# A change to a kernel

A Trainium2 kernel in raw Bass. Each change is traced through the code before it is run; then its result is given, and at the end why.

## The inputs

The reference program's inputs, by name, type and shape:

~~~text
x: float32 [2, 1024, 256]
ctx_1024: float32 [2, 77, 256]
g_xattn: float32 [2]
g_ffn: float32 [2]
L0_xattn_W: float32 [256, 256]
L0_xattn_b: float32 [256]
L0_ffn_ln1_g: float32 [256]
L0_ffn_ln1_b: float32 [256]
L0_ffn_w1: float32 [1024, 256]
L0_ffn_b1: float32 [1024]
L0_ffn_ln2_g: float32 [1024]
L0_ffn_ln2_b: float32 [1024]
L0_ffn_w2: float32 [256, 1024]
L0_ffn_b2: float32 [256]
L1_xattn_Wk1: float32 [256, 256]
L1_xattn_Wq1: float32 [256, 256]
L1_xattn_Wv1: float32 [256, 256]
L1_xattn_Wk2: float32 [256, 256]
L1_xattn_Wq2: float32 [256, 256]
L1_xattn_Wv2: float32 [256, 256]
L1_xattn_W1: float32 [256, 256]
L1_xattn_b1: float32 [256]
L1_xattn_W2: float32 [256, 256]
L1_xattn_b2: float32 [256]
L1_xattn_gamma: float32 [256]
L1_xattn_beta: float32 [256]
L1_ffn_Wg: float32 [256, 8]
L1_ffn_bg: float32 [8]
L1_ffn_W1: float32 [8, 256, 1024]
L1_ffn_b1: float32 [8, 1024]
L1_ffn_W2: float32 [8, 1024, 256]
L1_ffn_b2: float32 [8, 256]
~~~

## The kernel

This version passes the check below. Parts that the changes do not touch are left out, as marked.

~~~python
from contextlib import ExitStack
import concourse.bass as bass
from concourse import mybir
F32 = mybir.dt.float32
BF16 = mybir.dt.bfloat16
I32 = mybir.dt.int32
U32 = mybir.dt.uint32
ALU = mybir.AluOpType
ACT = mybir.ActivationFunctionType
X = mybir.AxisListType.X
P = 128
MAGIC = 1.5 * 2.0 ** 23
# ... lines 13 to 20 left out
):
    B, S, D = x.shape
    C = ctx_in.shape[1]
    H = w1.shape[0]
    E = Wg.shape[1]
    DC, HC = D // P, H // P
    NT = B * S // P
    TB = S // P
    G = 4
    GB = TB // G
# ... lines 31 to 37 left out
    assert D == 256 and S == 1024 and H == 1024 and TILES % U == 0 and TB == GB * G
    EW = 2 * DC * H + 2 * HC * D
    BLK = 1024
    EBLK = EW // 2 // BLK
    BITS = 3
    assert E <= 1 << BITS
    EARLY = 5
# ... lines 45 to 49 left out
    with ExitStack() as stack:
        def sem(name):
            return stack.enter_context(nc.semaphore(name))
# ... lines 53 to 55 left out
        def bank(k):
            return ps[:, k, :]
# ... lines 58 to 71 left out
        logits = keep("logits", [P, NT, E])
        Wg_s = keep("Wg_s", [P, DC, E])
        bg_s = keep("bg_s", [P, E])
        e2b_s = keep("e2b_s", [E, D])
        zero_col = keep("zero_col", [P, 1])
        def expert_w1(e, part):
            return EWS[:, e, part * DC * H:(part + 1) * DC * H].rearrange("p (c h) -> p c h", c=DC)
        def expert_w2(e):
            return EWS[:, e, 2 * DC * H:EW].rearrange("p (m a d) -> p m a d", m=HC, a=2)
        def block_parts(e, k):
# ... lines 82 to 84 left out
            return tuple(expert_w2(e)[:, m:m + HC // 2, part, :] for part in range(2))
# ... lines 86 to 181 left out
        first_v, then_v, nT_v, n_v, QmT_v, P_v, PT_v = carve(
            [GB * DC * G * P, GB * DC * G * P, DC * S, TB * D, DC * S, S, S])
        assert 2 * GB * DC * G * P >= 4 * H and 2 * GB * DC * G * P + DC * S + TB * D <= NG * G * D + NG * DC * G * P
        assert 2 * GB * DC * G * P <= EW // 2
        nT = nT_v.rearrange("p (c s) -> p c s", c=DC)
        QmT = QmT_v.rearrange("p (c s) -> p c s", c=DC)
        n3 = n_v.rearrange("p (t d) -> p t d", t=TB)
# ... lines 189 to 195 left out
        VP = sb3o("VP", [P, TB, DV])
        acc = sb3o("acc", [P, B, GB, G, D])
        s2raw = sb3o("s2raw", [P, B, GB, G, C])
        negmax = sb3o("negmax", [P, TB])
        rowsum = sb3o("rowsum", [P, TB])
        rowinv = sb3o("rowinv", [P, TB])
# ... lines 202 to 259 left out
        both = EWS[:, 0:2, :].rearrange("p e n -> p (e n)").bitcast(F32).rearrange(
            "p (t k d) -> p t k d", t=NT, k=K)
        stage_done, waited_alone = sem("stage_done"), sem("waited_alone")
        in_x = [sem(f"in_x{g}") for g in range(NG)]
        in_first, in_w12, in_w, in_gates = sem("in_first"), sem("in_w12"), sem("in_w"), sem("in_gates")
        in_vec, in_vec2, in_late = sem("in_vec"), sem("in_vec2"), sem("in_late")
        block_in = [sem("block_in0"), sem("block_in1")]
        block_high, block_split = sem("block_high"), sem("block_split")
        const_made, gates_made = sem("const_made"), sem("gates_made")
        su_psum, su_copied, su_abs, su_scale, su_rounded, su_tern = (sem(n) for n in (
            "su_psum", "su_copied", "su_abs", "su_scale", "su_rounded", "su_tern"))
        a_moments, a_rstd, a_h, a_hT = (sem(n) for n in ("a_moments", "a_rstd", "a_h", "a_hT"))
        a_shifted, a_probs, a_pT, a_total, a_relu, a_centred = (sem(n) for n in (
# ... lines 273 to 279 stand in the diff
            "f_scaled", "f_q", "f_qT_psum", "f_qT", "f_y"))
        c_moments, c_rstd, c_n, c_nT_psum, c_nT = (sem(n) for n in (
            "c_moments", "c_rstd", "c_n", "c_nT_psum", "c_nT"))
        c_qm_psum, c_qm, c_vp_psum, c_vp = (sem(n) for n in ("c_qm_psum", "c_qm", "c_vp_psum", "c_vp"))
        c_scores, c_max, c_exp, c_pT_psum, c_pT, c_att, c_acc = (sem(n) for n in (
            "c_scores", "c_max", "c_exp", "c_pT_psum", "c_pT", "c_att", "c_acc"))
        d_moments = [sem(f"d_moments{g}") for g in range(GB)]
        d_rstd = [sem(f"d_rstd{g}") for g in range(GB)]
        d_shift, d_exp, d_pT, d_norm2, d_nT, d_bias = (sem(n) for n in (
# ... lines 289 to 297 stand in the diff
        m_rows = [sem(f"m_rows{u}") for u in range(U)]
        m_out = [sem(f"m_out{u}") for u in range(U)]
# ... lines 300 to 306 stand in the diff
            eng.wait_ge(s, n)
            eng.sem_inc(waited_alone, 1)
        def stage_end(eng, n):
            eng.drain().then_inc(stage_done, 1)
            wait_alone(eng, stage_done, 5 * n)
        END_1, END_2, END_3, END_5 = 1, 2, 3, 4
        class Ring:
            def __init__(self, name, first, size, steps, groups):
                self.first, self.size, self.steps, self.groups = first, size, steps, groups
                self.full = [sem(f"{name}_full{k}") for k in range(size)]
                self.read = [sem(f"{name}_read{k}") for k in range(size)]
            def use(self, turn, g, what, half=0):
                use = turn * self.groups * sum(size for _, size in self.steps)
                for name, size in self.steps:
                    if name == what:
                        return use + g * size + half
                    use += self.groups * size
            def bank(self, *which):
                return bank(self.first + self.use(*which) % self.size)
            def wait(self, eng, *which):
                n = self.use(*which)
                eng.wait_ge(self.full[n % self.size], n // self.size + 1)
            def free(self, *which):
                return self.read[self.use(*which) % self.size]
            def fill(self, eng, *which):
                n = self.use(*which)
                if n >= self.size:
# ... lines 334 to 341 stand in the diff
            return ap.unsqueeze(1).to_broadcast([P, G, ap.shape[-1]])
        B2_BANKS = (4, 6, 0, 4)
        LATE = (E - 1 - EARLY) * EBLK
        SU_TRANSPOSED = {1: "W", 5: "Wq1", 6: "Wk1", 7: "Wq2", 8: "Wv1"}
        block = stack.enter_context(nc.Block())
        @block.sync
        def _(sp):
            def vec(dst, src, s):
                sp.dma_start(dst, src.partition_broadcast(P)).then_inc(s, 16)
            def mat(dst, src, s):
                sp.dma_start(dst, src.rearrange("(c p) n -> p c n", p=P)).then_inc(s, 16)
            def group_in(g):
                sp.dma_start(res[:, G * g:G * (g + 1), :], x_tiles[:, G * g:G * (g + 1), :]).then_inc(in_x[g], 16)
# ... lines 355 to 367 left out
            for name, src in (("Wq1", Wq1), ("Wk1", Wk1), ("Wq2", Wq2), ("Wv1", Wv1), ("Wk2", Wk2), ("Wv2", Wv2)):
                mat(raw[name], src, in_w)
# ... lines 370 to 374 left out
            for dst, src in ((F1_s, F1), (F2_s, F2), (Wg_s, Wg)):
                mat(dst[:], src, in_late)
            sp.dma_start(e2b_s[:], e2b).then_inc(in_late, 16)
            for dst, src in ((f2b_s, f2b), (gamma_s, gamma), (beta_s, beta), (bg_s, bg)):
                vec(dst[:], src, in_late)
# ... lines 380 to 409 left out
            def store_split(b, g):
                sp.wait_ge(d_lo, GB * b + g + 1)
                sp.dma_start(split_rows[(TB * b + G * g) * P:(TB * b + G * (g + 1)) * P, :].rearrange(
# ... lines 413 to 431 left out
            for n in range(NT // Z):
                sp.dma_start(both[:, Z * n:Z * (n + 1), :, :].rearrange("p j k d -> p j (k d)"),
                             choice_rows[n * Z * P * K:(n + 1) * Z * P * K, :].rearrange(
                                 "(j p k) d -> p j (k d)", p=P, k=K)).then_inc(z_in[n], 16)
            for n in range(NT // Z):
                sp.wait_ge(z_sum, n + 1)
                sp.dma_start(out_tiles[:, Z * n:Z * (n + 1), :], res[:, Z * n:Z * (n + 1), :]).then_inc(z_out, 16)
            sp.wait_ge(z_out, 16 * (NT // Z))
        @block.gpsimd
        def _(pool):
# ... lines 442 to 449 left out
            pool.affine_select(out=ident[:], in_=ident[:], compare_op=ALU.not_equal, fill=1.0,
                               base=0, pattern=[[-1, P]], channel_multiplier=1)
            pool.affine_select(out=ident16[:], in_=ident16[:], compare_op=ALU.not_equal, fill=1.0,
                               base=0, pattern=[[-1, P]], channel_multiplier=1)
            pool.affine_select(out=causal[:], in_=causal[:], compare_op=ALU.is_ge, fill=MASKED,
# ... lines 455 to 467 left out
            def a_add_b2(g):
                pool.wait_ge(a_centred, g + 1)
                r = res[:, G * g:G * (g + 1), :]
                pool.tensor_tensor(r, r, rows4(b2_s[:]), ALU.add).then_inc(a_b2, 1)
# ... lines 472 to 518 left out
            def split_late(first, end):
                for at in range(first, end):
                    n = EARLY + at // EBLK
                    split_block(n, ORDER[n], at % EBLK)
            def d_rsqrt(b, g, n):
                pool.wait_ge(d_moments[g], 4 * b + n + 1)
                rsqrt(rstd[:, GB + g, :], moments[:, GB + g, :, 1], 1.0, L1_EPS if n < 3 else LN_EPS,
                      minus_half[:], d_rstd[g])
            def add_bias(b, g):
                pool.wait_ge(d_nT, GB * b + g + 1)
                a = acc[:, b, g, :, :]
                pool.tensor_tensor(a, a, rows4(f2b_s[:]), ALU.add).then_inc(d_bias, 1)
            for b in range(B + 1):
                if 0 < b < B:
                    for g in range(GB):
                        c_rsqrt(b, g)
                if b == 0:
# ... lines 536 to 560 stand in the diff
            pool.iota(iota_e[:], pattern=[[1, E]], base=0, channel_multiplier=0,
                      allow_small_or_imprecise_dtypes=True)
            pool.iota(iota_p[:], pattern=[[1, P]], base=0, channel_multiplier=0,
                      allow_small_or_imprecise_dtypes=True)
            pool.iota(iota_j[:], pattern=[[1, TILES]], base=0, channel_multiplier=0,
                      allow_small_or_imprecise_dtypes=True)
            pool.iota(code_in[:], pattern=[[0, NT], [1, K]], base=1, channel_multiplier=K,
                      allow_small_or_imprecise_dtypes=True)
            pool.iota(code_tile[:], pattern=[[K * P, NT], [0, K]], base=0, channel_multiplier=0,
                      allow_small_or_imprecise_dtypes=True)
            pool.iota(pad_row[:], pattern=[[0, 1]], base=SLOTS + 1, channel_multiplier=1,
                      allow_small_or_imprecise_dtypes=True)
            pool.drain()
            pool.affine_select(out=strictly_lower[:], in_=strictly_lower[:], compare_op=ALU.is_gt, fill=0.0,
                               base=0, pattern=[[1, P]], channel_multiplier=-1)
            pool.drain().then_inc(r_const, 1)
# ... lines 577 to 606 left out
        def _(act):
# ... lines 608 to 622 left out
            def su_copy(n):
# ... lines 624 to 627 left out
                elif n in SU_TRANSPOSED:
                    act.activation(raw[SU_TRANSPOSED[n] + "T"].rearrange("p c d -> p (c d)"), at, ACT.Copy)
                elif n == 14:
# ... lines 631 to 634 left out
                elif n < 17:
# ... lines 636 to 640 left out
            def a_copy(g, what, dst, n, done):
                for c in range(n):
                    a_ring.wait(act, 0, g, what, c)
                    src = a_ring.bank(0, g, what, c)[0:dst(c).shape[0], :]
                    act.activation(dst(c), src.bitcast(BF16) if what == "qT" else src, ACT.Copy
                                   ).then_inc(a_ring.free(0, g, what, c), 1)
# ... lines 647 to 666 left out
            for g in range(NG):
                a_copy(g, "pT", lambda c: probsT[:, g, :], 1, a_pT)
            for n in range(7, 11):
                su_copy(n)
            for g in range(NG):
                act.wait_ge(a_total, g + 1)
                for h in range(2):
                    a_ring.wait(act, 0, g, "att", h)
                    for j in (2 * h, 2 * h + 1):
                        last = act.activation(h1[:, g, j, :],
                                              a_ring.bank(0, g, "att", h)[:, (j % 2) * D:(j % 2 + 1) * D],
                                              ACT.Relu, scale=total[:, g, j:j + 1])
                    last.then_inc(a_ring.free(0, g, "att", h), 1)
# ... lines 680 to 694 left out
            act.wait_ge(a_inverseT_psum, 1)
# ... lines 696 to 716 left out
            def c_copy_nT(b, g):
                act.wait_ge(c_nT_psum, GB * b + g + 1)
                for c in range(DC):
                    last = act.activation(nT[:, c, g * 512:(g + 1) * 512], bank(DC * g + c), ACT.Copy)
# ... lines 721 to 741 left out
            def c_copy_vp(b, i):
                act.wait_ge(c_vp_psum, TB * b + i + 1)
                act.activation(VP[:, i, :], bank((8 + i) % 5)[:, 0:DV], ACT.Copy).then_inc(c_vp, 1)
            def c_tile(b, i):
                L = (i + 1) * P
                act.wait_ge(c_max, TB * b + i + 1)
                if i:
                    act.wait_ge(c_pT_psum, TB * b + i)
                act.activation(Pr[:, 0:L], ps[:, 0:2, :].rearrange("p a n -> p (a n)")[:, 0:L], ACT.Exp,
                               bias=negmax[:, i:i + 1], accum_out=rowsum[:, i:i + 1]).then_inc(c_exp, 1)
                act.wait_ge(c_pT_psum, TB * b + i + 1)
                act.activation(PT[:, 0:L], ps[:, 2:4, :].rearrange("p a n -> p (a n)")[:, 0:L],
                               ACT.Copy).then_inc(c_pT, 1)
            def d_exponential(b, g):
                act.wait_ge(d_shift, GB * b + g + 1)
# ... lines 757 to 767 stand in the diff
            def d_copy_nT(b, g):
                d_copy(b, g, "nT", lambda c: ffT[:, g, c, :], DC, d_nT)
            def d_copy_pre(b, g):
                if b:
                    act.wait_ge(d_stored, 16 * GB * b)
                d_copy(b, g, "pre", lambda c: preT[:, g, c, :], DC, d_pre, bias=f1b_s)
            def d_copy_n4T(b, g):
                d_copy(b, g, "n4T", lambda c: ffT[:, g, c, :], DC, d_n4T)
            def d_relu_norm3(b, g):
                act.wait_ge(d_norm3, GB * b + g + 1)
                act.activation(acc[:, b, g, :, :], acc[:, b, g, :, :], ACT.Relu).then_inc(d_relu, 1)
            def d_high(b, g):
                act.wait_ge(d_n4, GB * b + g + 1)
                act.activation(split3[:, g, :, 0:D], acc[:, b, g, :, :], ACT.Copy).then_inc(d_hi, 1)
            for b in range(B):
                y = b - 1
                if y >= 0:
                    d_exponential(y, 0)
# ... lines 786 to 788 left out
                if y >= 0:
                    d_exponential(y, 1)
                    d_copy_pT(y, 0)
                c_copy_qm(b, 0)
                c_copy_qm(b, 1)
                if y >= 0:
                    d_copy_pT(y, 1)
                c_copy_qm(b, 2)
                c_copy_qm(b, 3)
                for i in range(TB):
                    c_copy_vp(b, i)
                for i in range(TB):
# ... lines 801 to 805 left out
                    if i < 2:
                        d_copy_nT(y, i)
                    elif i == 2:
                        d_copy_pre(y, 0)
                    elif i == 3:
                        d_copy_pre(y, 1)
                    elif i == 5:
                        d_relu_norm3(y, 0)
                    elif i == 6:
                        d_relu_norm3(y, 1)
                    elif i == 7:
                        d_high(y, 0)
                        d_high(y, 1)
                if y >= 0:
                    d_copy_n4T(y, 0)
                    d_copy_n4T(y, 1)
            def high_late(first, end):
# ... lines 823 to 836 stand in the diff
            act.wait_ge(r_cT_psum, 1)
            for n in range(NT // 4):
                last = act.activation(combineT[:, 4 * n:4 * n + 4, :].rearrange("e t p -> e (t p)"),
                                      ps[0:E, 4 + n, :], ACT.Copy)
            last.then_inc(r_cT, 1)
            for k in range(EBLK):
                high_block(E - 1, ORDER[E - 1], k)
            def hidden(j, v, e):
                act.wait_ge(m_hid_psum, j + 1)
                for m in range(HC):
                    last = act.activation(hid[:, v, m * P:(m + 1) * P],
                                          bank(2 + 2 * v + m // 4)[:, (m % 4) * P:(m % 4 + 1) * P],
                                          ACT.Gelu_apprx_tanh, bias=expert_b1[:, bass.ds(e * HC + m, 1)])
# ... lines 850 to 852 left out
            act.wait_ge(r_expert, 1)
# ... lines 854 to 860 left out
        def _(dve):
# ... lines 862 to 887 left out
            for g in range(NG):
                a_ring.wait(dve, 0, g, "scores")
# ... lines 890 to 894 left out
                dve.sem_inc(a_ring.free(0, g, "scores"), 1)
# ... lines 896 to 947 left out
            dve.tensor_tensor(inverse_parts[:, :, :, 2], cols(rest, 3), inverse_parts[:, :, :, 1], ALU.subtract
                              ).then_inc(a_inverse, 1)
# ... lines 950 to 986 left out
            def c_moments_of(b, g):
                group_moments(lambda j: res[:, TB * b + G * g + j, :], g, c_moments)
            def c_normalise(b, g):
                dve.wait_ge(c_rstd, GB * b + g + 1)
                normalise(lambda j: n3[:, G * g + j, :], lambda j: res[:, TB * b + G * g + j, :], g)
# ... lines 992 to 1011 left out
            def c_attended(b, i):
                g, j = i // G, i % G
                dve.wait_ge(c_att, TB * b + i + 1)
# ... lines 1015 to 1019 left out
                dve.tensor_scalar(s2raw[:, b, g, j, :], o[:, D:DV], rowinv[:, i:i + 1], None, ALU.mult
                                  ).then_inc(c_acc, 1)
            def c_tile(b, i):
                L = (i + 1) * P
                dve.wait_ge(c_scores, TB * b + i + 1)
# ... lines 1025 to 1028 left out
            def d_shift_scores(b, g):
                dve.drain()
                dve.tensor_reduce(top3[:, g, :], s2raw[:, b, g, :, :], X, ALU.max)
                dve.drain()
                dve.tensor_tensor(s2raw[:, b, g, :, :], s2raw[:, b, g, :, :], cols(top3[:, g, :], C),
                                  ALU.subtract).then_inc(d_shift, 1)
            def norm_start(b, g):
                group_moments(lambda j: acc[:, b, g, j, :], GB + g, d_moments[g])
                for j in range(G):
                    a = acc[:, b, g, j, :]
                    dve.scalar_tensor_tensor(a, a, moments[:, GB + g, j, 0:1], gamma_s[:],
                                             ALU.subtract, ALU.mult)
            def norm_end(b, g, n):
                dve.drain()
                dve.wait_ge(d_rstd[g], 4 * b + n + 1)
                for j in range(G):
                    a = acc[:, b, g, j, :]
# ... lines 1046 to 1053 stand in the diff
                dve.drain()
                dve.reciprocal(total3[:, g, :], total3[:, g, :])
                dve.drain()
                for h, at, read in halves(b, g, "att"):
                    for j in (2 * h, 2 * h + 1):
                        a = acc[:, b, g, j, :]
                        last = dve.scalar_tensor_tensor(a, at[:, (j % 2) * D:(j % 2 + 1) * D],
                                                        total3[:, g, j:j + 1], a, ALU.mult, ALU.add)
                    last.then_inc(read, 1)
                dve.drain()
            def d_norm1_to_norm2(b, g):
                norm_end(b, g, 0)
                d_attended(b, g)
                norm_start(b, g)
            def d_end_norm2(b, g):
                norm_end(b, g, 1)
                dve.drain().then_inc(d_norm2, 1)
            def d_leaky_relu(b, g):
                dve.wait_ge(d_pre, GB * b + g + 1)
                dve.scalar_tensor_tensor(ffT[:, g, :, :], preT[:, g, :, :], 0.2, preT[:, g, :, :],
                                         ALU.mult, ALU.max).then_inc(d_hT, 1)
            def d_fed_forward(b, g):
                dve.wait_ge(d_bias, GB * b + g + 1)
                for h, at, read in halves(b, g, "ff"):
                    a = acc[:, b, g, 2 * h:2 * h + 2, :].rearrange("p j d -> p (j d)")
                    dve.tensor_tensor(a, at, a, ALU.add).then_inc(read, 1)
                dve.drain()
                norm_start(b, g)
            def d_end_norm3(b, g):
                norm_end(b, g, 2)
                dve.drain().then_inc(d_norm3, 1)
            def d_to_stream(b, g):
                r = res[:, TB * b + G * g:TB * b + G * (g + 1), :]
                dve.wait_ge(d_relu, GB * b + g + 1)
                dve.scalar_tensor_tensor(r, acc[:, b, g, :, :], gates[:, 1:2], r, ALU.mult, ALU.add)
                dve.drain()
                group_moments(lambda j: res[:, TB * b + G * g + j, :], GB + g, d_moments[g])
            def d_norm4(b, g):
                dve.wait_ge(d_rstd[g], 4 * b + 4)
                normalise(lambda j: acc[:, b, g, j, :], lambda j: res[:, TB * b + G * g + j, :], GB + g)
                dve.drain().then_inc(d_n4, 1)
            def d_low(b, g):
                dve.wait_ge(d_hi, GB * b + g + 1)
# ... lines 1097 to 1107 stand in the diff
                    c_moments_of(b, 0)
                    c_moments_of(b, 1)
                if y >= 0:
                    d_shift_scores(y, 0)
                if b:
                    c_normalise(b, 0)
                    c_normalise(b, 1)
                if y >= 0:
                    d_shift_scores(y, 1)
                    norm_start(y, 0)
                    norm_start(y, 1)
                    d_norm1_to_norm2(y, 0)
                    d_norm1_to_norm2(y, 1)
                for i in range(TB):
# ... lines 1122 to 1124 left out
                    if i < 2:
                        d_end_norm2(y, i)
                    elif i == 3:
                        d_leaky_relu(y, 0)
                    elif i == 4:
                        d_leaky_relu(y, 1)
                        d_fed_forward(y, 0)
                    elif i == 5:
                        d_fed_forward(y, 1)
                        d_end_norm3(y, 0)
                    elif i == 6:
                        d_end_norm3(y, 1)
                        d_to_stream(y, 0)
                        d_to_stream(y, 1)
                    elif i == 7:
                        d_norm4(y, 0)
                        d_norm4(y, 1)
                c_attended(b, TB - 1)
                if y >= 0:
                    d_low(y, 0)
# ... lines 1145 to 1158 stand in the diff
            dve.tensor_tensor(pe_exp[:], logits[:], cols(gsum[:], E), ALU.subtract).then_inc(r_shift, 1)
            dve.wait_ge(r_exp, 1)
            dve.tensor_reduce(gsum[:], pe_exp[:], X, ALU.add)
            for t in range(NT):
                dve.max(gtop[:, t, :], pe_exp[:, t, :])
            dve.drain()
            for t in range(NT):
                dve.max_index(gidx[:, t, :], gtop[:, t, :], pe_exp[:, t, :])
            dve.tensor_reduce(denom[:], gtop[:, :, 0:K], X, ALU.add)
            dve.drain()
            dve.scalar_tensor_tensor(denom[:], gsum[:], 1e-8, denom[:], ALU.mult, ALU.add)
            dve.tensor_copy(gidx_f[:], gidx[:, :, 0:K])
            dve.drain()
            dve.reciprocal(denom[:], denom[:])
            dve.wait_ge(r_const, 1)
# ... lines 1174 to 1177 left out
            dve.tensor_tensor(count[:], onehot[:, :, 0, :], onehot[:, :, 1, :], ALU.add).then_inc(r_count, 1)
# ... lines 1179 to 1185 left out
            dve.wait_ge(r_prefix, 1)
# ... lines 1187 to 1220 left out
            dve.drain().then_inc(r_expert, 1)
# ... lines 1222 to 1237 left out
            for a, part in enumerate((code_in, code_tile)):
                dve.tensor_tensor(coded[:, :, a, :], hot_hi[:], cols(part[:].rearrange("p t k -> p (t k)"), TILES),
                                  ALU.mult)
            lo_flat = place_lo[:].rearrange("p t k -> p (t k)")
            for q in range(NTK // 8):
                if q >= 2:
                    dve.wait_ge(r_hot_used, q - 1)
                dve.tensor_tensor(hot_lo[:, q % 2, :, :], iota_p[:].unsqueeze(1).to_broadcast([P, 8, P]),
                                  cols(lo_flat[:, 8 * q:8 * q + 8], P), ALU.is_equal).then_inc(r_hot, 1)
            dve.wait_ge(r_code, 1)
# ... lines 1248 to 1329 left out
            for n in range(NT // Z):
                dve.wait_ge(z_in[n], 16)
                for k in range(K):
                    for t in range(Z * n, Z * (n + 1)):
# ... lines 1334 to 1338 left out
        def _(pe):
# ... lines 1340 to 1349 left out
            def su_step(n):
# ... lines 1351 to 1353 left out
                elif n == 14:
                    pe.wait_ge(su_copied, 14)
                elif n > 2:
# ... lines 1357 to 1362 left out
                elif n in SU_TRANSPOSED:
# ... lines 1364 to 1367 left out
                elif n == 2:
# ... lines 1369 to 1371 left out
                elif n == 3:
# ... lines 1373 to 1376 left out
                elif n == 4:
                    pe.wait_ge(su_abs, 1)
                    last = pe.matmul(at[:, 0:2], ones, w_abs, start=True, stop=True)
                elif n == 9:
                    last = pe.transpose(at[:, 0:E * HC + DC], bias_rows, ident[0:E * HC + DC, 0:E * HC + DC])
                elif n == 10:
# ... lines 1383 to 1386 left out
                elif n == 11:
# ... lines 1388 to 1390 left out
                elif n == 12:
# ... lines 1392 to 1394 left out
                elif n == 13:
# ... lines 1396 to 1398 left out
                elif n == 14:
# ... lines 1400 to 1402 left out
                elif n < 17:
# ... lines 1404 to 1420 left out
            for g in range(NG):
                pe.wait_ge(a_h, g + 1)
                for c in range(DC):
                    at, full = a_ring.fill(pe, 0, g, "hT", c)
                    for j in range(G):
                        last = pe.transpose(at[:, j * P:(j + 1) * P], h1[:, g, j, c * P:(c + 1) * P], ident[:])
                    last.then_inc(full, 1)
            pe.wait_ge(su_copied, 4)
            for g in range(NG):
                pe.wait_ge(a_hT, g + 1)
                at, full = a_ring.fill(pe, 0, g, "scores")
# ... lines 1432 to 1434 left out
                last.then_inc(full, 1)
# ... lines 1436 to 1439 left out
            for g in range(NG):
                pe.wait_ge(a_probs, g + 1)
                at, full = a_ring.fill(pe, 0, g, "pT")
                for j in range(G):
                    last = pe.transpose(at[0:C, j * P:(j + 1) * P], probs[:, g, j, :], ident[:])
                last.then_inc(full, 1)
            for n in range(7, 11):
                su_step(n)
            for g in range(NG):
                pe.wait_ge(a_pT, g + 1)
                for h in range(2):
                    at, full = a_ring.fill(pe, 0, g, "att", h)
# ... lines 1452 to 1454 left out
                    last.then_inc(full, 1)
            for n in range(11, 19):
                su_step(n)
            for g in range(NG):
                pe.wait_ge(a_q, g + 1)
                at, full = a_ring.fill(pe, 0, g, "qT")
# ... lines 1461 to 1464 left out
                last.then_inc(full, 1)
            pe.wait_ge(a_inverse, 1)
# ... lines 1467 to 1470 left out
            last.then_inc(a_inverseT_psum, 1)
# ... lines 1472 to 1516 left out
            def c_queries(b, g):
                pe.wait_ge(c_nT, GB * b + g + 1)
                if b and g == 0:
                    pe.wait_ge(c_acc, TB * b)
                for o in range(DC):
                    product(bank((4 + DC * g + o) % 5), lambda c: M1[:, c, o * P:(o + 1) * P],
                            lambda c: nT[:, c, g * 512:(g + 1) * 512]).then_inc(c_qm_psum, 1)
            def c_values(b, i):
                if 1 <= i <= 4:
                    pe.wait_ge(c_qm, DC * GB * b + i)
                elif i > 4:
                    pe.wait_ge(c_vp, TB * b + i - 4)
                product(bank((8 + i) % 5)[:, 0:DV], lambda c: nT[:, c, i * P:(i + 1) * P],
                        lambda c: WVA[:, b, c, :]).then_inc(c_vp_psum, 1)
            def c_score(b, i):
                L = (i + 1) * P
                for h in range((L + 511) // 512):
                    n = min(512, L - h * 512)
                    for c in range(DC):
                        last = pe.matmul(bank(h)[:, 0:n], QmT[:, c, i * P:(i + 1) * P],
                                         nT[:, c, h * 512:h * 512 + n], start=(c == 0),
# ... lines 1538 to 1540 left out
                                         start=False, stop=True)
                last.then_inc(c_scores, 1)
            def c_tile(b, i):
                pe.wait_ge(c_exp, TB * b + i + 1)
                for j in range(i + 1):
                    last = pe.transpose(bank(2 + j // 4)[:, (j % 4) * P:(j % 4 + 1) * P],
                                        Pr[:, j * P:(j + 1) * P], ident[:])
                last.then_inc(c_pT_psum, 1)
                if i + 1 < TB:
                    c_score(b, i + 1)
                pe.wait_ge(c_pT, TB * b + i + 1)
                if i:
                    pe.wait_ge(c_acc, TB * b + i)
                product(bank(4)[:, 0:DV], lambda j: PT[:, j * P:(j + 1) * P],
# ... lines 1555 to 1575 stand in the diff
                    last.then_inc(full, 1)
            def d_norm2T(b, g):
                pe.wait_ge(d_norm2, GB * b + g + 1)
                d_transposes(b, g, "nT")
# ... lines 1580 to 1592 stand in the diff
                    last.then_inc(full, 1)
            def d_norm4T(b, g):
                pe.wait_ge(d_n4, GB * b + g + 1)
# ... lines 1596 to 1602 stand in the diff
                last.then_inc(full, 1)
            for b in range(B):
                y = b - 1
                if b:
                    c_transposes(b, 0)
                    d_probsT(y, 0)
                    c_transposes(b, 1)
                c_queries(b, 0)
                if y >= 0:
                    d_probsT(y, 1)
                    d_attention(y, 0)
                c_queries(b, 1)
                for i in range(TB):
                    c_values(b, i)
                    if y >= 0 and i == 3:
                        d_attention(y, 1)
                pe.wait_ge(c_vp, TB * (b + 1))
                c_score(b, 0)
                for i in range(TB):
                    c_tile(b, i)
                    if y < 0:
                        continue
                    if i < 2:
                        d_norm2T(y, i)
                    elif i == 2:
                        d_first(y, 0)
                        d_first(y, 1)
                    elif i == 3:
                        d_second(y, 0)
                    elif i == 4:
                        d_second(y, 1)
                if y >= 0:
                    for g in range(GB):
# ... lines 1636 to 1644 stand in the diff
            flat_count = count[:].rearrange("p t e -> p (t e)")
            pe.matmul(bank(0)[:, 0:NT * E], strictly_lower[:], flat_count, start=True, stop=True)
            pe.matmul(bank(1)[:, 0:NT * E], ones5[:], flat_count, start=True, stop=True).then_inc(r_prefix, 1)
            pe.wait_ge(r_combine, 1)
            for t in range(NT):
                last = pe.transpose(ps[0:E, 4 + t // 4, (t % 4) * P:(t % 4 + 1) * P], combine[:, t, :], ident[:])
            last.then_inc(r_cT_psum, 1)
            pe.wait_ge(r_cT, 1)
            def second_biases(n):
                for j in range(4):
                    last = pe.matmul(bank(B2_BANKS[n] + j // 2)[:, (j % 2) * D:(j % 2 + 1) * D],
                                     combineT[:, 4 * n + j, :], e2b_s[:], start=True, stop=True)
                last.then_inc(r_b2, 1)
            second_biases(0)
            second_biases(1)
            for q in range(NTK // 8):
                pe.wait_ge(r_hot, q + 1)
# ... lines 1662 to 1666 left out
                last.then_inc(r_hot_used, 1)
                if q == NTK // 8 - 1:
                    pe.drain().then_inc(r_code, 1)
# ... lines 1670 to 1712 left out
            pe.wait_ge(r_expert, 1)
# ... lines 1714 to 1742 left out
def expert_w1_at(EWS, e, part, DC, H):
    mine = EWS[:, bass.ds(e, 1), :].rearrange("p o n -> p (o n)")
    return lambda c, m: mine[:, part * DC * H + c * H + m * P:part * DC * H + c * H + (m + 1) * P]
# ... lines 1746 to 1773 left out
~~~

## The check

Each version is built for the chip and then run in the instruction-level simulator with its race detector on. The run must end, and the outputs must be finite and agree with the reference within bounds. A version can fail by a data race, a semaphore race, a deadlock, NaN or inf, wrong values, a read of memory that it has not written, or a refusal by the build. The simulator fills memory that was never written with NaN and refuses most reads of bytes that still belong to an earlier tile.

## Change 1, to the kernel above

~~~diff
--- before.py
+++ after.py
@@ -273,7 +273,7 @@
             "a_shifted", "a_probs", "a_pT", "a_total", "a_relu", "a_centred"))
         a_rounded, a_q, a_qT, a_b2 = (sem(n) for n in ("a_rounded", "a_q", "a_qT", "a_b2"))
         in_b1, in_b1_rows, b1_high, b1_left = (sem(n) for n in ("in_b1", "in_b1_rows", "b1_high", "b1_left"))
-        a_inverse, a_inverseT_psum, a_inverseT = (sem(n) for n in ("a_inverse", "a_inverseT_psum", "a_inverseT"))
+        a_inverse, a_inverseT_psum = sem("a_inverse"), sem("a_inverseT_psum")
         f_hidden, f_gelu, f_mean, f_sq, f_rstd = (sem(n) for n in (
             "f_hidden", "f_gelu", "f_mean", "f_sq", "f_rstd"))
         f_scaled, f_q, f_qT_psum, f_qT, f_y = (sem(n) for n in (
@@ -289,9 +289,9 @@
             "d_shift", "d_exp", "d_pT", "d_norm2", "d_nT", "d_bias"))
         d_pre, d_hT, d_norm3, d_relu, d_n4, d_hi, d_lo, d_n4T, d_stored = (sem(n) for n in (
             "d_pre", "d_hT", "d_norm3", "d_relu", "d_n4", "d_hi", "d_lo", "d_n4T", "d_stored"))
-        r_const, r_exp, r_count, r_prefix, r_hot, r_hot_used, r_code, r_rows, r_expert = (
+        r_const, r_exp, r_count, r_prefix, r_hot, r_hot_used, r_code, r_expert = (
             sem(n) for n in ("r_const", "r_exp", "r_count", "r_prefix", "r_hot", "r_hot_used",
-                             "r_code", "r_rows", "r_expert"))
+                             "r_code", "r_expert"))
         r_shift, r_combine, r_cT_psum, r_cT, r_b2, r_b2_in = (sem(n) for n in (
             "r_shift", "r_combine", "r_cT_psum", "r_cT", "r_b2", "r_b2_in"))
         r_packed = sem("r_packed")
@@ -300,7 +300,7 @@
         m_src = sem("m_src")
         m_xT_psum, m_xT, m_hid_psum, m_hid, m_hid16, m_y_psum, m_y = (sem(n) for n in (
             "m_xT_psum", "m_xT", "m_hid_psum", "m_hid", "m_hid16", "m_y_psum", "m_y"))
-        Z = 2
+        Z = 4
         z_in = [sem(f"z_in{n}") for n in range(NT // Z)]
         z_sum, z_out = sem("z_sum"), sem("z_out")
         def wait_alone(eng, s, n):
@@ -334,8 +334,12 @@
                     eng.wait_ge(self.read[n % self.size], n // self.size)
                 return self.bank(*which), self.full[n % self.size]
         a_ring = Ring("a_ring", 0, 6, (("hT", 2), ("scores", 1), ("pT", 1), ("att", 2), ("qT", 1)), NG)
-        d_ring = Ring("d_ring", 5, 3, (("pT", 1), ("att", 2), ("nT", 2), ("pre", 2), ("ff", 2), ("n4T", 2),
-                                       ("logits", 1)), GB)
+        D_STEPS = (("pT", 1), ("att", 2), ("nT", 2), ("pre", 2), ("ff", 2), ("n4T", 2), ("logits", 1))
+        beside_ring, last_ring = Ring("beside", 5, 3, D_STEPS, GB), Ring("last", 0, 6, D_STEPS, GB)
+        def d_ring(b):
+            return beside_ring if b < B - 1 else last_ring
+        def d_turn(b):
+            return b if b < B - 1 else 0
         def cols(ap, n):
             return ap.unsqueeze(len(ap.shape)).to_broadcast(list(ap.shape) + [n])
         def rows4(ap):
@@ -536,25 +540,26 @@
                     for k in range(EBLK):
                         split_block(EARLY - 1, EARLY - 1, k)
                 else:
-                    last_turn = b == B
+                    y, last_turn = b - 1, b == B
                     for g in range(GB):
-                        d_rsqrt(b - 1, g, 0)
+                        d_rsqrt(y, g, 0)
                     if last_turn:
                         split_late(0, 2)
-                    d_rsqrt(b - 1, 0, 1)
-                    if last_turn:
-                        split_late(2, 4)
-                    d_rsqrt(b - 1, 1, 1)
-                    if last_turn:
-                        split_late(4, 5)
-                    for g in range(GB):
-                        add_bias(b - 1, g)
-                    if last_turn:
-                        split_late(5, 7)
+                        d_rsqrt(y, 0, 1)
+                        split_late(2, 3)
+                        add_bias(y, 0)
+                        d_rsqrt(y, 1, 1)
+                        split_late(3, 4)
+                        add_bias(y, 1)
+                    else:
+                        for g in range(GB):
+                            d_rsqrt(y, g, 1)
+                        for g in range(GB):
+                            add_bias(y, g)
                     for n in range(2, 4):
                         for g in range(GB):
-                            d_rsqrt(b - 1, g, n)
-            split_late(7, LATE)
+                            d_rsqrt(y, g, n)
+            split_late(4, LATE)
             stage_end(pool, END_3)
             pool.memset(strictly_lower[:], 1.0)
             pool.memset(ones5[:], 1.0)
@@ -757,11 +762,11 @@
                 act.activation(s2raw[:, b, g, :, :], s2raw[:, b, g, :, :], ACT.Exp).then_inc(d_exp, 1)
             def d_copy(b, g, what, dst, n, done, **how):
                 for c in range(n):
-                    d_ring.wait(act, b, g, what, c)
-                    src = d_ring.bank(b, g, what, c)
+                    d_ring(b).wait(act, d_turn(b), g, what, c)
+                    src = d_ring(b).bank(d_turn(b), g, what, c)
                     bias = {"bias": how["bias"][:, c:c + 1]} if how else {}
                     act.activation(dst(c), src[0:dst(c).shape[0], :], ACT.Identity if how else ACT.Copy, **bias
-                                   ).then_inc(d_ring.free(b, g, what, c), 1)
+                                   ).then_inc(d_ring(b).free(d_turn(b), g, what, c), 1)
                 act.drain().then_inc(done, 1)
             def d_copy_pT(b, g):
                 d_copy(b, g, "pT", lambda c: p2T[:, g, :], 1, d_pT)
@@ -823,14 +828,23 @@
                 for at in range(first, end):
                     n = EARLY + at // EBLK
                     high_block(n, ORDER[n], at % EBLK)
-            for part in (d_exponential, d_copy_pT, d_copy_nT, d_copy_pre, d_relu_norm3, d_high, d_copy_n4T):
-                if part == d_copy_nT:
-                    act.wait_ge(c_acc, TB * B)
-                    high_late(0, 6)
-                elif part == d_relu_norm3:
-                    high_late(6, LATE)
+            y = B - 1
+            for part in (d_exponential, d_copy_pT):
                 for g in range(GB):
-                    part(B - 1, g)
+                    part(y, g)
+            act.wait_ge(c_acc, TB * B)
+            high_late(0, 4)
+            d_copy_nT(y, 0)
+            d_copy_pre(y, 0)
+            high_late(4, 5)
+            d_copy_nT(y, 1)
+            d_copy_pre(y, 1)
+            high_late(5, LATE)
+            for g in range(GB):
+                d_relu_norm3(y, g)
+            for g in range(GB):
+                d_high(y, g)
+                d_copy_n4T(y, g)
             stage_end(act, END_3)
             act.wait_ge(r_shift, 1)
             act.activation(pe_exp[:], pe_exp[:], ACT.Exp).then_inc(r_exp, 1)
@@ -1046,8 +1060,8 @@
                     dve.scalar_tensor_tensor(a, a, rstd[:, GB + g, j:j + 1], beta_s[:], ALU.mult, ALU.add)
             def halves(b, g, what):
                 for h in range(2):
-                    d_ring.wait(dve, b, g, what, h)
-                    yield h, d_ring.bank(b, g, what, h), d_ring.free(b, g, what, h)
+                    d_ring(b).wait(dve, d_turn(b), g, what, h)
+                    yield h, d_ring(b).bank(d_turn(b), g, what, h), d_ring(b).free(d_turn(b), g, what, h)
             def d_attended(b, g):
                 dve.wait_ge(d_exp, GB * b + g + 1)
                 dve.tensor_reduce(total3[:, g, :], s2raw[:, b, g, :, :], X, ALU.add)
@@ -1097,11 +1111,11 @@
                 dve.tensor_tensor(split3[:, g, :, D:2 * D], acc[:, b, g, :, :], split3[:, g, :, 0:D],
                                   ALU.subtract).then_inc(d_lo, 1)
             def d_logits(b, g):
-                d_ring.wait(dve, b, g, "logits")
+                d_ring(b).wait(dve, d_turn(b), g, "logits")
                 t = TB * b + G * g
                 dve.tensor_tensor(logits[:, t:t + G, :],
-                                  d_ring.bank(b, g, "logits")[:, 0:G * E].rearrange("p (j e) -> p j e", j=G),
-                                  rows4(bg_s[:]), ALU.add).then_inc(d_ring.free(b, g, "logits"), 1)
+                                  d_ring(b).bank(d_turn(b), g, "logits")[:, 0:G * E].rearrange("p (j e) -> p j e", j=G),
+                                  rows4(bg_s[:]), ALU.add).then_inc(d_ring(b).free(d_turn(b), g, "logits"), 1)
             for b in range(B):
                 y = b - 1
                 if b:
@@ -1145,14 +1159,28 @@
                     d_low(y, 1)
                     d_logits(y, 0)
                     d_logits(y, 1)
+            y = B - 1
             for g in range(GB):
-                d_shift_scores(B - 1, g)
+                d_shift_scores(y, g)
             for g in range(GB):
-                norm_start(B - 1, g)
-            for part in (d_norm1_to_norm2, d_end_norm2, d_leaky_relu, d_fed_forward, d_end_norm3, d_to_stream, d_norm4,
-                         d_low, d_logits):
-                for g in range(GB):
-                    part(B - 1, g)
+                norm_start(y, g)
+            for g in range(GB):
+                d_norm1_to_norm2(y, g)
+                d_end_norm2(y, g)
+            d_leaky_relu(y, 0)
+            d_fed_forward(y, 0)
+            d_leaky_relu(y, 1)
+            d_end_norm3(y, 0)
+            d_fed_forward(y, 1)
+            d_to_stream(y, 0)
+            d_end_norm3(y, 1)
+            d_norm4(y, 0)
+            d_to_stream(y, 1)
+            d_low(y, 0)
+            d_norm4(y, 1)
+            d_low(y, 1)
+            for g in range(GB):
+                d_logits(y, g)
             stage_end(dve, END_3)
             dve.tensor_reduce(gsum[:], logits[:], X, ALU.max)
             dve.drain()
@@ -1555,21 +1583,21 @@
                         lambda j: VP[:, j, :], i + 1).then_inc(c_att, 1)
             def d_transposes(b, g, what):
                 for c in range(DC):
-                    at, full = d_ring.fill(pe, b, g, what, c)
+                    at, full = d_ring(b).fill(pe, d_turn(b), g, what, c)
                     for j in range(G):
                         last = pe.transpose(at[:, j * P:(j + 1) * P], acc[:, b, g, j, c * P:(c + 1) * P],
                                             ident[:])
                     last.then_inc(full, 1)
             def d_probsT(b, g):
                 pe.wait_ge(d_exp, GB * b + g + 1)
-                at, full = d_ring.fill(pe, b, g, "pT")
+                at, full = d_ring(b).fill(pe, d_turn(b), g, "pT")
                 for j in range(G):
                     last = pe.transpose(at[0:C, j * P:(j + 1) * P], s2raw[:, b, g, j, :], ident[:])
                 last.then_inc(full, 1)
             def d_attention(b, g):
                 pe.wait_ge(d_pT, GB * b + g + 1)
                 for h in range(2):
-                    at, full = d_ring.fill(pe, b, g, "att", h)
+                    at, full = d_ring(b).fill(pe, d_turn(b), g, "att", h)
                     for j in (2 * h, 2 * h + 1):
                         last = pe.matmul(at[:, (j % 2) * D:(j % 2 + 1) * D], p2T[:, g, j * P:(j + 1) * P],
                                          V2[:, b, :], start=True, stop=True)
@@ -1580,13 +1608,13 @@
             def d_first(b, g):
                 pe.wait_ge(d_nT, GB * b + g + 1)
                 for o in range(DC):
-                    at, full = d_ring.fill(pe, b, g, "pre", o)
+                    at, full = d_ring(b).fill(pe, d_turn(b), g, "pre", o)
                     product(at, lambda c: F1_s[:, c, o * P:(o + 1) * P], lambda c: ffT[:, g, c, :]
                             ).then_inc(full, 1)
             def d_second(b, g):
                 pe.wait_ge(d_hT, GB * b + g + 1)
                 for h in range(2):
-                    at, full = d_ring.fill(pe, b, g, "ff", h)
+                    at, full = d_ring(b).fill(pe, d_turn(b), g, "ff", h)
                     for j in (2 * h, 2 * h + 1):
                         last = product(at[:, (j % 2) * D:(j % 2 + 1) * D],
                                        lambda c: ffT[:, g, c, j * P:(j + 1) * P], lambda c: F2_s[:, c, :])
@@ -1596,7 +1624,7 @@
                 d_transposes(b, g, "n4T")
             def d_gate_logits(b, g):
                 pe.wait_ge(d_n4T, GB * b + g + 1)
-                at, full = d_ring.fill(pe, b, g, "logits")
+                at, full = d_ring(b).fill(pe, d_turn(b), g, "logits")
                 for j in range(G):
                     last = product(at[:, j * E:(j + 1) * E], lambda c: ffT[:, g, c, j * P:(j + 1) * P],
                                    lambda c: Wg_s[:, c, :])
@@ -1636,9 +1664,20 @@
                         d_norm4T(y, g)
                     for g in range(GB):
                         d_gate_logits(y, g)
-            for part in (d_probsT, d_attention, d_norm2T, d_first, d_second, d_norm4T, d_gate_logits):
+            y = B - 1
+            for part in (d_probsT, d_attention):
                 for g in range(GB):
-                    part(B - 1, g)
+                    part(y, g)
+            d_norm2T(y, 0)
+            d_first(y, 0)
+            d_norm2T(y, 1)
+            d_second(y, 0)
+            d_first(y, 1)
+            d_second(y, 1)
+            for g in range(GB):
+                d_norm4T(y, g)
+            for g in range(GB):
+                d_gate_logits(y, g)
             stage_end(pe, END_3)
             pe.wait_ge(r_const, 1)
             pe.wait_ge(r_count, 1)
~~~

### Trace

**Step 1. The hunks in order.**
- Semaphores `a_inverseT` and `r_rows` are removed.
- `Z` goes from 2 to 4, which affects `z_in`, the choice-row DMAs and the output DMAs.
- `d_ring` becomes a function: `beside_ring` (banks 5..7) for b < B-1, `last_ring` (banks 0..5, own semaphores) for b = B-1 with turn 0.
- Pool's last turn: new order of `d_rsqrt`, `add_bias` and `split_late`. Four splits precede the n = 2, 3 rsqrts, where seven did before.
- ACT `d_copy`: ring calls only.
- ACT tail: new order of the copies, `high_late` cut at 4, 5 and LATE.
- DVE `halves` and `d_logits`: ring calls. DVE tail: groups interleaved.
- PE fills: ring calls. PE tail: `d_first(y, 0)` before `d_norm2T(y, 1)`, `d_second(y, 0)` before `d_first(y, 1)`.

**Step 2. Removed names.** Does a printed line still use `a_inverseT` or `r_rows`? The printed lines wait on `a_inverseT_psum` and `r_expert`, not on the removed names. Omitted uses cannot be checked.

**Step 3. Z = 4.** `both` spans two experts, 2*8192 bf16 = 8192 fp32, or NT*K*D. One trip loads `both[:, 4n:4n+4]` from rows `n*Z*P*K` to `(n+1)*Z*P*K`, and "(j p k) d" gives j = 4. DVE waits `z_in[n]` at 16 and covers `range(Z * n, Z * (n + 1))`. The final SP wait is `16 * (NT // Z)`, one 16 per store. The shapes scale together; the DVE body and the `z_sum` increment are left out.

**Step 4. Can `last_ring` fill banks 0..4 before stage C has finished with them?** Its first six fills take no read wait. The first is preceded by `pe.wait_ge(d_exp, GB * b + g + 1)`. ACT increments `d_exp` after waiting for `d_shift`, and DVE increments that after `dve.drain()` following the last `c_attended`, so bank 4 has been read. The attention matmul also waited on `c_pT`, ACT's read of banks 2 and 3, and the scores in 0 and 1 were read before `c_exp`. Bank 5 was last used by `beside_ring` for use 21, n4T of group 1; ACT's `d_copy` drains before `d_n4T`, for which PE waited in `d_gate_logits`. The handover is ordered.

**Step 5. Do the reordered fills keep bank order?** Uses: pT 0,1; att 2..5; nT 6..9; pre 10..13; ff 14..17; n4T 18..21; logits 22,23. PE's order gives:
- pT banks 0,1; att g0 banks 2,3; att g1 banks 4,5.
- nT g0 banks 0,1 (read >= 1).
- pre g0 banks 4,5 (>= 1, DVE's att g1).
- nT g1 banks 2,3 (>= 1, att g0).
- ff g0 banks 2,3 (>= 2, nT g1).
- pre g1 banks 0,1 (>= 2, nT g0).
- ff g1 banks 4,5 (>= 2, pre g0).
- n4T banks 0..3 and logits 4,5 (>= 3).

Each bank's uses rise in PE order, so no threshold can be met by a wrong reader.

**Step 6. Does the ring order close a cycle by itself?** pre g0 needs DVE's `d_norm1_to_norm2(y, 1)`. DVE first runs `d_end_norm2(y, 0)`, needing `d_rstd[0]` from Pool's `d_rsqrt(y, 0, 1)`; that stands after `split_late(0, 2)` only. Next `d_end_norm2(y, 1)` needs `d_rsqrt(y, 1, 1)`, which stands behind `add_bias(y, 0)` and so behind `d_copy_nT(y, 0)`; PE fills that as soon as `d_norm2` rises for g0. ff g0 needs nT g1 copied, and ACT does that before waiting for pre g1. These links resolve.

**Step 7. The weight blocks: how many does each queue demand, and when?** EW = 2*2*1024 + 2*8*256 = 8192, so EBLK = 8192/2/1024 = 4. E <= 8, and the passing `high_late(0, 6)` needs LATE >= 6, so E = 8 and LATE = 2*4 = 8. The blocks are 0..7. ACT makes the high half and Pool the split. The names `block_in = [sem("block_in0"), sem("block_in1")]`, `block_high` and `block_split` point to two staging slots refilled after the split. The bodies of `high_block`, `split_block` and the SP loads are left out, so this depth is inferred. With two slots, high k needs split k-2.

First trips: `high_late(0, 4)` needs splits 0 and 1, which Pool does in `split_late(0, 2)`. `high_late(4, 5)` needs split 2, and `split_late(2, 3)` comes before `add_bias(y, 0)`. Both fit exactly.

**Step 8. The last trips.** `high_late(5, LATE)` covers blocks 5, 6 and 7. Block 5 needs split 3, and `split_late(3, 4)` stands after `d_rsqrt(y, 1, 1)`, which is met. Block 6 needs split 4, and block 7 split 5. Those stand in `split_late(4, LATE)`, after the loop `for n in range(2, 4)` over both groups.

What does that loop need? n = 2 needs `norm_start` in `d_fed_forward`, available for both groups without more ACT work. n = 3 for g0 waits `d_moments[0]` at 4b+4, which comes from `d_to_stream(y, 0)`. That begins with `dve.wait_ge(d_relu, GB * b + g + 1)`. ACT increments `d_relu` in `d_relu_norm3`, which the new tail places after `high_late(5, LATE)`.

The circle: ACT at high 6 waits for a loaded block; SP's load waits for split 4; Pool's split 4 stands behind `d_rsqrt(y, 0, 3)`; that waits for DVE; DVE waits for `d_relu`; ACT gives `d_relu` only after high 7. No member can advance.

**Step 9. Was the circle open before the change?** The old ACT tail also ran `high_late(6, LATE)` before `d_relu_norm3`, but the old Pool did `split_late(5, 7)` ahead of the n = 2, 3 loop, so splits 0..6 were done and highs 6 and 7 needed only 4 and 5. The new order withdraws splits 4..6 from that place. A depth of four would be just enough for high 7 with splits 0..3. The pair of `block_in` semaphores speaks against it, as does the new pacing of 4 highs on 2 splits and 5 on 3. The Trainium skill's DMA page asks for one semaphore per in-flight slot, which fits two slots.

**Step 10. Remaining DVE places.** `d_leaky_relu(y, 1)` between `d_fed_forward(y, 0)` and `d_end_norm3(y, 0)` touches group 1 only, and `norm_end` begins with a drain. `d_norm4(y, 0)` waits `d_rstd[0]` at 4b+4 and is drained before `d_low`. `add_bias` comes after `d_nT` and before `d_fed_forward` through `d_bias`. These are ordered.

**Step 11. Weighing.** The ring change and the DVE order close. The fault is the circle of step 8, met on every schedule if the staging holds two (or three) blocks, and nothing before it is wrong in the printed lines. The unseen depth is the only escape. The forecast is a hang in the last turn, with ACT at block 6, Pool at `d_rsqrt(y, 0, 3)` and DVE at `d_relu`.

Verdict before the run: it deadlocks (chance of passing: 21 in 100).

### Result

The version deadlocked.

~~~text
DeadlockException: Deadlock detected!
simulate(): machine quiescent with 14 timeline(s) still parked — deadlock:
  Core 0: DVE waits for ACT, ACT waits for SP, SP waits for PL, PL waits for DVE.
  The program has branches, so an instruction said to be still to come may never run.
  Core 0: DVE is stuck at I-3007 (TensorScalarPtr, kernel.py:1102): d_relu (Sem184) is 2 and must be >= 3. ACT I-1295 (Activation, kernel.py:783) would add 1, but comes 2 instructions after I-1291, where ACT is stuck; 1 more instruction would add to it.
~~~

## Trying a fix

Step 8 found this circle. With GB = 2, DVE's `d_relu` >= 3 is the last turn's group 0. ACT I-1291, two instructions before I-1295, is likely block 6's high half. Pool must supply splits 4 and 5 ahead of its n = 2, 3 loop.

~~~diff
--- before.py
+++ after.py
@@ -552,4 +552,5 @@
                         split_late(3, 4)
                         add_bias(y, 1)
+                        split_late(4, 7)
                     else:
                         for g in range(GB):
@@ -560,5 +561,5 @@
                         for g in range(GB):
                             d_rsqrt(y, g, n)
-            split_late(4, LATE)
+            split_late(7, LATE)
             stage_end(pool, END_3)
             pool.memset(strictly_lower[:], 1.0)
~~~

Splits 4 to 6 again precede the n = 2, 3 loop, as in the passing version, so highs 6 and 7 no longer need `d_relu`. High 5 needs only split 3 and copies that Pool has already served, so split 5 cannot close a new circle. Every block is still split once, in order. The left-out SP loads and the `Z = 4` stage, which the hang hid, are the remaining risk. Chance of passing: 85 in 100.

The patched version passed the check.

The pass confirms that the patch cures the fault; the staging depth stays inferred from left-out lines, and the patched version was not run on a chip. The cause's "must supply splits 4 and 5 ahead of its n = 2, 3 loop" is too strong: ahead of `d_rsqrt(y, 0, 3)` is enough. The patch gives up part of the new pacing: the n = 2 rsqrts again stand behind splits 4 to 6.

## Why change 1 failed

The rule that decides the case comes from the code and the message: on in-order queues, no wait is met if its increment stands behind that wait in a circle. Before the change, `split_late(4, 5)` and `split_late(5, 7)` ahead of the n = 2, 3 loop kept the circle open. A chip is harmed too: the Trainium skill's page on debugging hangs lists unsatisfiable semaphore waits as a cause (not run).

The trace in hindsight. The forecast was right, and step 8 decided it. Step 6 is false in "that stands after `split_late(0, 2)` only": `d_rsqrt(y, 0, 1)` also stands behind both `d_rsqrt(y, g, 0)`; these need only `norm_start`, so nothing changes. Steps 7, 8 and 9 rested on left-out staging code: the two-slot depth was inferred. The first result settles that SP waits for Pool and rules out the four-slot escape of step 9, but does not print which block ACT stood at. The pass of the patched version does not settle the depth either.

To carry over. When work on a staging buffer that several queues share is reordered on any of them, check for each block that the instruction which frees its slot does not stand behind a wait that needs, directly or through other queues, work placed after that block on the queue which waits for it.
